# A change to a kernel

A Trainium2 kernel in raw Bass. Each change is traced through the code before it is run; then its result is given, and at the end why.

## The inputs

From the reference program:

~~~python
kernel_name = 'mk_decoder_postln_d2_seqx_r4_0fb831'
~~~

The reference program's inputs, by name, type and shape:

~~~text
x: float32 [8, 256, 256]
ctx_1024: float32 [8, 256, 256]
L0_attn_Wq: float32 [256, 256]
L0_attn_Wk: float32 [256, 256]
L0_attn_Wv: float32 [256, 256]
L0_attn_Wo: float32 [256, 256]
L0_attn_bo: float32 [256]
L0_attn_ln_g: float32 [256]
L0_attn_ln_b: float32 [256]
L0_attn_q_gamma: float32 [64]
L0_attn_k_gamma: float32 [64]
L0_xattn_wq_w: float32 [256, 1024]
L0_xattn_wq_b: float32 [1024]
L0_xattn_wk_w: float32 [256, 1024]
L0_xattn_wk_b: float32 [1024]
L0_xattn_wv_w: float32 [256, 1024]
L0_xattn_wv_b: float32 [1024]
L0_xattn_mk: float32 [1, 128, 1024]
L0_xattn_mv: float32 [1, 128, 1024]
L0_xattn_wo_w: float32 [1024, 256]
L0_xattn_wo_b: float32 [256]
L0_ffn_gamma: float32 [256]
L0_ffn_beta: float32 [256]
L0_ffn_Wr: float32 [256, 8]
L0_ffn_br: float32 [8]
L0_ffn_W1: float32 [8, 256, 1024]
L0_ffn_b1: float32 [8, 1024]
L0_ffn_W2: float32 [8, 1024, 256]
L0_ffn_b2: float32 [8, 256]
L1_attn_A_log: float32 [256, 16]
L1_attn_D: float32 [256]
L1_attn_dt_proj_w: float32 [256, 64]
L1_attn_dt_proj_b: float32 [256]
L1_attn_x_proj_w: float32 [64, 256]
L1_attn_B_proj_w: float32 [16, 256]
L1_attn_C_proj_w: float32 [16, 256]
L1_xattn_Wq: float32 [256, 256]
L1_xattn_bq: float32 [256]
L1_xattn_Wk: float32 [256, 256]
L1_xattn_bk: float32 [256]
L1_xattn_Wv: float32 [256, 256]
L1_xattn_bv: float32 [256]
L1_xattn_Wo: float32 [256, 256]
L1_xattn_bo: float32 [256]
L1_ffn_Wg: float32 [256, 8]
L1_ffn_Wu: float32 [8, 256, 512]
L1_ffn_Wd: float32 [8, 512, 256]
L1_ffn_W1: float32 [256, 512]
L1_ffn_W2: float32 [512, 256]
~~~

## The kernel

This version passes the check below. Parts that the changes do not touch are left out, as marked.

~~~python
import concourse.bass as bass
from concourse import mybir
from contextlib import ExitStack
ALU = mybir.AluOpType
ACT = mybir.ActivationFunctionType
AX = mybir.AxisListType
TOP_K = 2
SLOTS = 256
LN_EPS = 1e-5
RMS_EPS = 1e-8
SCALE = 64 ** -0.5
DT_MIN, DT_MAX = 0.001, 0.1
def attention_layers(nc, sems, x_in, ctx_in, x, empty, w):
    fp32, fp32r = mybir.dt.float32, mybir.dt.float32r
    B, S, D = x_in.shape
    HX, MEM = 16, w["mvx"].shape[0]
    P0, PX = 2, HX // 2
    ND, KD = S // 128, D // 128
# ... lines 19 to 28 left out
    with ctx:
        def sb(n, shape, dt=fp32):
            return ctx.enter_context(nc.sbuf_tensor(f"a_{n}", shape, dt))
# ... lines 32 to 34 left out
        def pair_of(n, shape):
            return [sb(n + part, shape, fp32r) for part in ("_high", "_low")]
# ... lines 37 to 79 left out
        mv = {n: sb(f"mv_{n}", [128, ND, 2]) for n in ("x", "x1", "xo")}
# ... lines 81 to 84 left out
        ps = [ctx.enter_context(nc.psum_tensor(f"a_ps{n}", [128, 512], fp32)) for n in range(8)]
        ps_s, PT_BANK, LAST_PT_BANK = ps[0:3], 3, 4
        rows = lambda b: x[:, ND * b:ND * b + ND, :]
        tok = lambda s: slice(s * 128, s * 128 + 128)
# ... lines 89 to 93 left out
        pt_bank = lambda n: ps[PT_BANK if n < NS // 2 else PT_BANK + n % 2]
# ... lines 95 to 99 left out
            return (v - lag) // 4 if v >= lag and (v - lag) % 4 == 0 and (v - lag) // 4 < UNITS // 4 else None
        JOBS_AT = {}
        def put(v, kind, b, part=0, parts=1):
            if 0 <= b < B:
                JOBS_AT.setdefault(v, []).append((kind, b, part, parts))
        for t in range(-3, B + 3):
# ... lines 106 to 114 stand in the diff
            v = NS + UX * i
            for at, kind, b in ((0, "k6", i), (1, "k7", i), (2, "q3", i), (11, "q4", i), (16, "q5", i), (16, "ctxT", i + 1), (17, "q6", i),
                                (18, "q7", i), (19 if i >= 0 else 17, "x1T", i + 1), (19, "k0", i + 1), (20, "k1", i + 1), (21, "k2", i + 1), (22, "k3", i + 1),
                                (23, "k4", i + 1), (24, "q0", i + 1), (29, "q1", i + 1), (30, "k5", i + 1), (31, "q2", i + 1)):
                put(v + at, kind, b)
            for p in range(PX):
                put(v + 3 + p, "ox", i - 1, p, PX)
            for s in range(ND):
                for part in range(KD):
                    put(v + 12 + 2 * s + part, f"v{s}1", i, part, KD)
# ... lines 125 to 131 stand in the diff
        for v in range(FIRST, END):
            m = pair_at(v, V_LAG)
            for kind, b, part, parts in JOBS_AT.get(v, []) + ([("pv", m, 0, 1)] if m is not None else []):
                if part == 0:
                    if kind in FIXED and v <= SHARED_TO:
                        bank = FIXED[kind]
# ... lines 138 to 146 left out
                if part == parts - 1 and kind != "pv":
# ... lines 148 to 151 left out
        LAST_IN_PT_BANK = max(b for kind, b in BANK if kind == "pv" and BANK[kind, b] == LAST_PT_BANK)
        CHUNKS = [("wo0", 0, 2)] + [("wk", c, 5 + 3 * c) for c in range(4)] + [("mk", c, 16 + 2 * c) for c in range(2)] \
            + [("wv", c, 20 + 3 * c) for c in range(4)] + [("wq", c, 34 + 3 * c) for c in range(4)] + [("wox", c, NS + 18 + 2 * c) for c in range(4)]
        CHUNK_AT = {v: (n, name, c) for n, (name, c, v) in enumerate(CHUNKS)}
        SPLIT_DONE = {name: n + 1 for n, (name, c, v) in enumerate(CHUNKS)}
# ... lines 157 to 183 left out
        def wait_drained(eng, job):
            kind, b = job
            if kind == "pv":
                eng.wait_ge(o_split, b + 1)
            elif kind == "xnT":
                eng.wait_ge(high, HIGH[job] + 1)
            elif kind in ("qk0", "qk1"):
                eng.wait_ge(qk_normed, 2 * b + int(kind[2]) + 1)
            elif kind in ("qkT0", "qkT1"):
                eng.wait_ge(qk_low, 2 * b + int(kind[3]) + 1)
            elif kind == "vs":
                eng.wait_ge(vs_ready, b + 1)
            elif kind == "oself":
# ... lines 197 to 219 left out
        with nc.Block() as block:
# ... lines 221 to 254 left out
            def _(pool):
# ... lines 256 to 265 left out
                def take_root(name, b):
                    pool.wait_ge(ln_var[name], b + 1)
                    nc.gpsimd.tensor_scalar(root[name][:], mv[name][:, :, 1], LN_EPS, None, ALU.add).then_inc(ln_eps[name], 1)
                    pool.wait_ge(ln_eps[name], b + 1)
                    nc.gpsimd.tensor_tensor(root[name][:], root[name][:], minus_half[:], ALU.pow).then_inc(ln_root[name], 1)
                def low_rows(b):
                    pool.wait_ge(high, HIGH["xnT", b] + 1)
                    nc.gpsimd.tensor_tensor(xT[1][:], xnf[:], xT[0][:], ALU.subtract).then_inc(xT_low, 1)
                def add_bias(b, bias, done):
                    nc.gpsimd.tensor_tensor(rows(b), rows(b), bias[:].unsqueeze(1).to_broadcast([128, ND, D]), ALU.add).then_inc(done, 1)
                for v in range(FIRST, END):
# ... lines 277 to 281 left out
                    if r == 4 and 0 <= t + 3 < B:
                        take_root("x", t + 3)
                    if r == 5 and 0 <= t - 2 < B:
                        take_root("x1", t - 2)
# ... lines 286 to 294 left out
                    if r == 13 and 0 <= i - 1 < B:
                        take_root("xo", i - 1)
                    if v - 1 in CHUNK_AT:
                        n, name, c = CHUNK_AT[v - 1]
                        pool.wait_ge(w_high, n + 1)
                        nc.gpsimd.tensor_tensor(chunk_of(name, c, split[name][1]), chunk_of(name, c, staged[name]),
                                                chunk_of(name, c, split[name][0]), ALU.subtract).then_inc(w_low, 1)
            @block.scalar
            def _(act):
                nc.scalar.preload_act_table_set("natural_log_exp_and_others")
                def job(kind, b):
                    act.wait_ge(job_raw, NUMBER[kind, b] + 1)
                    return ps[BANK[kind, b]]
                def drain(kind, b):
                    bank = job(kind, b)
                    if (kind, b) == ("qkT0", 0):
                        act.wait_ge(s_scaled, 1)
                    if kind == "xnT":
# ... lines 313 to 320 left out
                    elif kind in ("qk0", "qk1"):
                        nc.scalar.activation(sq[:, int(kind[2]), :], bank[:], ACT.Square).then_inc(squared, 1)
                    elif kind in ("qkT0", "qkT1"):
                        for n, dst in enumerate((qself, kself)):
# ... lines 325 to 327 left out
                    elif kind == "vs":
# ... lines 329 to 360 left out
                for v in range(FIRST, END):
# ... lines 362 to 368 left out
                    if m is not None:
                        act.wait_ge(o_raw, m + 1)
                        dst = oTs[0][:, m % P0, :] if m < SELF_PAIRS else oT[0][:, m % PX, :]
                        nc.scalar.copy(dst, ps[BANK["pv", m]][:, 0:S]).then_inc(o_high, 1)
# ... lines 373 to 386 left out
            def _(dve):
                def job(kind, b):
                    dve.wait_ge(job_raw, NUMBER[kind, b] + 1)
                    return ps[BANK[kind, b]]
                def first_reader(kind, b):
                    bank = job(kind, b)
                    if kind == "oself":
# ... lines 394 to 398 left out
                    else:
                        s, half = int(kind[1]), int(kind[2])
                        of = slice(half * 512, half * 512 + 512)
                        nc.vector.tensor_tensor(vx[:, s, of], bank[:], bvx[:, of], ALU.add).then_inc(vx_ready, 1)
                def low_part(kind, b):
                    dve.wait_ge(high, HIGH[kind, b] + 1)
                    bank = ps[BANK[kind, b]]
                    if kind in ("qkT0", "qkT1"):
                        of = tok(int(kind[3]))
                        for n, dst in enumerate((qself, kself)):
                            last = nc.vector.scalar_tensor_tensor(dst[1][:, b % 2, :, of], bank[:, 256 * n:256 * n + 256].rearrange("p (m s) -> p m s", m=P0),
                                                                  qkg[:, n:n + 1], dst[0][:, b % 2, :, of], ALU.mult, ALU.subtract)
                        last.then_inc(qk_low, 1)
                    elif kind == "ctxT":
                        nc.vector.tensor_tensor(cT[1][:], by_kd(bank[:]), cT[0][:], ALU.subtract).then_inc(c_low, 1)
                    elif kind == "x1T":
                        nc.vector.tensor_tensor(xT[1][:], by_kd(bank[:]), xT[0][:], ALU.subtract).then_inc(x1_low, 1)
                    elif kind[0] == "k":
                        p = int(kind[1])
                        nc.vector.scalar_tensor_tensor(ks[1][:, p, 0:S], bank[:, 0:S], bkx[:, p:p + 1], ks[0][:, p, 0:S], ALU.add, ALU.subtract).then_inc(k_low, 1)
                    else:
                        p = int(kind[1])
                        nc.vector.scalar_tensor_tensor(qs[1][:, p % Q_RING, :], bank[:, 0:S], bqx[:, p:p + 1], qs[0][:, p % Q_RING, :],
                                                       ALU.add, ALU.subtract).then_inc(q_low, 1)
                def norm_stats(name, b):
                    for s in range(ND):
                        last = nc.vector.bn_stats(st[name][:, s, :], x[:, ND * b + s, :])
                    last.then_inc(ln_stats[name], 1)
                def norm_aggr(name, b):
                    dve.wait_ge(ln_stats[name], b + 1)
                    for s in range(ND):
                        last = nc.vector.bn_aggr(mv[name][:, s, :], st[name][:, s, :])
                    last.then_inc(ln_var[name], 1)
                def normalise(name, b, dst):
                    dve.wait_ge(ln_root[name], b + 1)
                    for s in range(ND):
                        last = nc.vector.tensor_scalar(dst[:, s, :], x[:, ND * b + s, :], mv[name][:, s, 0:1], root[name][:, s:s + 1], ALU.subtract, ALU.mult)
# ... lines 436 to 446 left out
                def norm_qk(b, s):
                    dve.wait_ge(rms_done, b + 1)
                    bank = ps[BANK[f"qk{s}", b]]
                    nc.vector.tensor_tensor(sq[:, s, :].rearrange("p (h d) -> p h d", d=64), bank[:].rearrange("p (h d) -> p h d", d=64),
                                            rms_root[:, s * 8:s * 8 + 8].unsqueeze(2).to_broadcast([128, 8, 64]), ALU.mult).then_inc(qk_normed, 1)
                for v in range(FIRST, END):
# ... lines 453 to 462 left out
                    if m is not None:
                        dve.wait_ge(o_high, m + 1)
                        parts = [t_[:, m % P0, :] for t_ in oTs] if m < SELF_PAIRS else [t_[:, m % PX, :] for t_ in oT]
                        nc.vector.tensor_tensor(parts[1], ps[BANK["pv", m]][:, 0:S], parts[0], ALU.subtract).then_inc(o_split, 1)
# ... lines 467 to 475 left out
                    for kind, b in DONE_AT.get(v, []):
                        if kind[0] == "o" or kind[0:2] in ("v0", "v1"):
                            first_reader(kind, b)
                        elif kind in WITH_HIGH and kind != "xnT":
# ... lines 480 to 483 left out
                    if 0 <= t + 3 < B:
                        b = t + 3
                        if r == 2:
                            dve.wait_ge(x_loaded[b], 16)
                            norm_stats("x", b)
                        if r == 3:
                            norm_aggr("x", b)
                        if r == 6:
                            if b >= 1:
                                dve.wait_ge(job_raw, NUMBER["xnT", b - 1] + 1)
                            normalise("x", b, xn)
                    if 0 <= t - 2 < B:
                        b = t - 2
                        if r == 4:
                            dve.wait_ge(x1_sum, b + 1)
                            norm_stats("x1", b)
# ... lines 500 to 504 left out
                    if 0 <= i < B:
                        if r == 12:
                            dve.wait_ge(xo_sum, i + 1)
                            norm_stats("xo", i)
# ... lines 509 to 518 left out
                    if v == FIRST + 7:
                        dve.wait_ge(qkv_high, 1)
                        nc.vector.tensor_tensor(wqkv[1], staged["wqkv"], wqkv[0], ALU.subtract).then_inc(qkv_low, 1)
                dve.wait_ge(ln_done["xo"], B)
            @block.tensor
            def _(pe):
# ... lines 525 to 537 left out
                def scores(u):
# ... lines 539 to 549 left out
                    for a, b in ((0, 0), (1, 0), (0, 1)):
                        for h in range(2):
                            of = slice(64 * h, 64 * h + 64)
# ... lines 553 to 569 left out
                def weighted_values(m):
# ... lines 571 to 573 left out
                    if BEFORE["pv", m] is not None:
                        wait_drained(pe, BEFORE["pv", m])
# ... lines 576 to 582 left out
                    for k in range(kx):
                        for h in range(2):
                            last = nc.tensor.matmul(ps[BANK["pv", m]][64 * h:64 * h + 64, 0:S], vals[:, k, p * 128 + 64 * h:p * 128 + 64 * h + 64],
                                                    pT[:, m % 2, h, k, :], start=(k == 0), stop=(k == kx - 1))
                    last.then_inc(o_raw, 1)
                def run_job(kind, b, part, parts):
                    bank = ps[BANK[kind, b]]
                    if part == 0 and BEFORE[kind, b] is not None:
                        wait_drained(pe, BEFORE[kind, b])
                    if kind == "xnT":
                        pe.wait_ge(ln_done["x"], b + 1)
                        last = transposed(bank, xn)
                    elif kind == "vs":
# ... lines 596 to 599 left out
                    elif kind in ("qk0", "qk1"):
                        s = int(kind[2])
                        last = product(bank[:], [(both(xT, lambda t: t[:, k, tok(s)]), both(wqkv, lambda t: t[:, k, 0:2 * D])) for k in range(KD)])
                    elif kind in ("qkT0", "qkT1"):
# ... lines 604 to 607 left out
                    elif kind == "oself":
# ... lines 609 to 618 left out
                    elif kind == "ox":
                        pe.wait_ge(o_split, SELF_PAIRS + PX * b + part + 1)
                        pe.wait_ge(w_low, SPLIT_DONE["wox"])
                        for s in range(ND):
                            last = product(bank[:, s * D:s * D + D], [(both(oT, lambda t: t[:, part, tok(s)]), both(wox, lambda t: t[:, part, :]))],
                                           start=(part == 0 and s == 0), stop=(part == PX - 1 and s == ND - 1))
# ... lines 625 to 633 left out
                    else:
                        s, half, k = int(kind[1]), int(kind[2]), part
# ... lines 636 to 638 left out
                    if part == parts - 1:
# ... lines 640 to 654 left out
def moe_layer(nc, block, sems, name, x, x_out, ready, arrivals, carried, early_loads, w_router, b_router, ln_rows, w_up, b_up, w_down, b_down, table, results, act, shared, renorm):
    fp32, fp32r, i32, u32 = mybir.dt.float32, mybir.dt.float32r, mybir.dt.int32, mybir.dt.uint32
    D = x.shape[2]
# ... lines 658 to 671 left out
    AHEAD = 3 if FT > 4 else 2
    X_STEP = FT - 2
    assert X_STEP > FT - 1 - AHEAD and (shared or 3 < FT - AHEAD)
    GROUP = 4
    GROUPS = TT // GROUP
# ... lines 677 to 684 stand in the diff
    columns = lambda j: 128 * parts_of(j)
    half_at = lambda j: 2 * ORDER[j - TILES_SHARED] if parts_of(j) == 2 else DOUBLES + ORDER[j - TILES_SHARED]
    transfers = lambda j, bufs: 16 * sum(parts_of(i) for i in range(TILES_SHARED, j + 1) if i % bufs == j % bufs)
    single = lambda n: n >= shared and parts_of(n - shared + TILES_SHARED) == 1
    split_weights = lambda n: not single(n)
# ... lines 690 to 714 left out
    with ctx:
        def sb(n, shape, dt=fp32):
            return ctx.enter_context(nc.sbuf_tensor(f"{name}_{n}", shape, dt))
# ... lines 718 to 733 left out
        ones = sb("ones", [128, 128])
# ... lines 735 to 738 left out
        stats = sb("stats", [128, TT, 6])
        mv = sb("mv", [128, TT, 2])
        rstd = sb("rstd", [128, TT])
        xT_r = sb("xT_r", [128, 2, KD, 256 if shared else 128])
        prob = carried["logits"] if shared else sb("prob", [128, TT, E])
        red = sb("red", [128, TT])
# ... lines 745 to 815 left out
        ps = [ctx.enter_context(nc.psum_tensor(f"{name}_ps{n}", [128, 512], fp32)) for n in range(8)]
        ps_h, ps_t, ps_r = ps[0:4], ps[6], ps[7] if shared else ps[3]
        ps_ct = ps[7][:, D:2 * D]
        ps_lg, ps_rank, ps_tot, ps_id = ps_r[:, 0:TT * E], ps_r[:, TT * E:2 * TT * E], ps_r[:, 2 * TT * E:3 * TT * E], ps_r[:, 3 * TT * E:3 * TT * E + COLS]
        ps_wt = ps[7][:, 0:2 * COLS].rearrange("p (v n) -> p v n", v=2)
        ps_hid = [ps[r][:, 0:SLOTS] for r in range(RING)]
        ps_y = [ps[4 + b][:].rearrange("p (s d) -> p s d", s=2) for b in range(2)]
# ... lines 823 to 841 left out
        def make_low(op, n, c, done):
            wb = n % W_SETS
            op(chunk(c, (w1s[wb][1], w2s[wb][1])), chunk(c, arrived(n)),
               chunk(c, (w1s[wb][0], w2s[wb][0])), ALU.subtract).then_inc(done, 1)
# ... lines 846 to 854 left out
        s_var = sem("s_var"); s_rstd = sem("s_rstd"); s_double = sem("s_double")
# ... lines 856 to 858 left out
        w_high = sem("w_high"); w_low_pool = sem("w_low_pool"); w_low_dve = sem("w_low_dve"); bias_ready = sem("bias_ready"); min_ready = sem("min_ready")
        h_raw = sem("h_raw"); h_act = sem("h_act"); h_high = sem("h_high"); h_high_act = sem("h_high_act"); h_split = sem("h_split"); h_whole = sem("h_whole"); h_used = sem("h_used")
        y_copied = sem("y_copied")
        s_wt = sem("s_wt"); s_by_number = sem("s_by_number"); s_low_hot = sem("s_low_hot"); s_numbers = sem("s_numbers"); s_from = sem("s_from"); s_by_weight = sem("s_by_weight"); s_weights = sem("s_weights"); s_pool = sem("s_pool"); weighted = sem("weighted"); landed = [sem(f"landed{b}") for b in range(Y_BUFS)]; b1_loaded = [sem(f"b1_loaded{b}") for b in range(B_BUFS)]
        s_sum = sem("s_sum")
        if arrivals is None:
# ... lines 865 to 874 stand in the diff
        def _(sp):
            rows_ready(sp)
            if ln_rows is not None:
                for n in range(2):
                    sp.dma_start(bcast[:, n, :], ln_rows[n].partition_broadcast(128)).then_inc(s_rows[n], 16)
            if not shared:
# ... lines 881 to 910 left out
            for g in range(GROUPS):
                t = slice(g * GROUP, (g + 1) * GROUP)
# ... lines 913 to 933 left out
            if arrivals is not None:
                for part, done in zip(arrived_parts, arrived_sems):
                    sp.dma_start(arrived_rows[:, part], result_rows[:, part]).then_inc(done, 16)
            else:
                for n, part in enumerate(PARTS):
                    sp.dma_start(fin[:, part], result_rows[:, part]).then_inc(s_fin[n], 16)
                for n, part in enumerate(PARTS):
                    if n < LAST:
                        sp.wait_ge(s_norm, n + 1)
                    else:
                        sp.wait_ge(s_ended, 1)
                    sp.dma_start(by_tile(x_out)[:, part, :], x[:, part, :]).then_inc(s_out, 16)
                sp.wait_ge(s_out, 16 * len(PARTS))
        @block.gpsimd
        def _(pool):
# ... lines 949 to 956 left out
            nc.gpsimd.memset(ones[:], 1.0).then_inc(s_gconst, 1)
# ... lines 958 to 971 left out
            nc.gpsimd.affine_select(out=tri[:], in_=ones[:], compare_op=ALU.is_gt, fill=0.0, base=0,
# ... lines 973 to 980 left out
            def link(ins):
                chain[0] += 1
                ins.then_inc(s_pool, 1)
                pool.wait_ge(s_pool, chain[0])
            def slot_weights():
# ... lines 986 to 988 left out
                link(nc.gpsimd.tensor_tensor(wt_low[:], by_choice, wt_high[:], ALU.subtract))
                pool.wait_ge(s_numbers, 1)
                for part, values in enumerate((wt_high, wt_low)):
                    value = values[:].rearrange("p k t -> p (k t)").unsqueeze(2).to_broadcast([128, PAIRS, COLS])
                    link(nc.gpsimd.tensor_tensor(digits[:, :, part, :], high_hot, value, ALU.mult))
# ... lines 994 to 1000 left out
            def destinations():
# ... lines 1002 to 1004 left out
                link(nc.gpsimd.tensor_tensor(pad[:], dump[:], pad[:], ALU.subtract))
                link(nc.gpsimd.tensor_tensor(pad[:], pad[:], row_f[:], ALU.subtract))
# ... lines 1007 to 1044 left out
            if arrivals is None:
                link(nc.gpsimd.memset(minus_half[:], -0.5))
                for n, part in enumerate(PARTS[:LAST]):
                    pool.wait_ge(s_mv, n + 1)
                    link(nc.gpsimd.tensor_scalar(rstd[:, part], mv[:, part, 1], LN_EPS, None, ALU.add))
                    link(nc.gpsimd.tensor_tensor(rstd[:, part], rstd[:, part], minus_half[:, 0:part.stop - part.start], ALU.pow))
                    link(nc.gpsimd.tensor_scalar(shift[:, part], mv[:, part, 0], -1.0, None, ALU.mult))
                    nc.gpsimd.tensor_tensor(shift[:, part], shift[:, part], rstd[:, part], ALU.mult).then_inc(s_shift, 1)
        @block.scalar
        def _(act_e):
            rows_ready(act_e)
            def take_root(cols, count):
                act_e.wait_ge(s_var, count)
                nc.scalar.activation(rstd[:, cols], rstd[:, cols], ACT.Sqrt).then_inc(s_rstd, 1)
# ... lines 1059 to 1069 left out
            def scale_row(t):
# ... lines 1071 to 1073 left out
                nc.scalar.activation(xn_of(t), xn_of(t), ACT.Copy, scale=rstd[:, t:t + 1]).then_inc(s_scaled, 1)
            for g in range(GROUPS if not shared else 0):
                if ln_rows is not None and g == 0:
                    take_root(slice(0, GROUP), 1)
                    for t in range(GROUP):
                        scale_row(t)
                for t in range(g * GROUP, (g + 1) * GROUP):
# ... lines 1081 to 1084 left out
                    if ln_rows is not None and t + GROUP < TT:
                        if t % GROUP == 0:
                            take_root(slice((g + 1) * GROUP, (g + 2) * GROUP), g + 2)
# ... lines 1088 to 1153 left out
            for j in range(TILES):
# ... lines 1155 to 1157 left out
                    elif j + 1 < TILES:
                        hidden(j + 1, ft + AHEAD - FT)
                    if new_weights(j + LOOK):
                        high_part(weights_of(j + LOOK), j + LOOK, ft)
                    if rows_at(j, ft) is not None:
                        split_x_high(rows_at(j, ft))
# ... lines 1164 to 1173 stand in the diff
                    last.then_inc(s_norm, 1)
                act_e.wait_ge(s_norm, LAST)
        @block.vector
        def _(dve):
            rows_ready(dve)
            chain, norms = [0], [0]
            def link(ins):
                chain[0] += 1
                ins.then_inc(s_dve, 1)
                dve.wait_ge(s_dve, chain[0])
            def norm_stats(cols):
                group = range(cols.start, cols.stop)
                for t in group:
                    last = nc.vector.bn_stats(stats[:, t, :], x[:, t, :])
                link(last)
                for t in group:
                    last = nc.vector.bn_aggr(mv[:, t, :], stats[:, t, :])
                link(last)
                nc.vector.tensor_scalar(rstd[:, cols], mv[:, cols, 1], LN_EPS, None, ALU.add).then_inc(s_var, 1)
            def inverse_root(cols, done=None):
                norms[0] += 1
                dve.wait_ge(s_rstd, norms[0])
                taken = nc.vector.reciprocal(rstd[:, cols], rstd[:, cols])
# ... lines 1197 to 1200 left out
            for g in range(GROUPS):
# ... lines 1202 to 1204 left out
                if ln_rows is not None:
                    norm_stats(slice(g * GROUP, (g + 1) * GROUP))
                    if g == 0:
                        dve.wait_ge(s_rows[0], 16)
                    for t in range(g * GROUP, (g + 1) * GROUP):
                        nc.vector.scalar_tensor_tensor(xn_of(t), x[:, t, :], mv[:, t, 0:1], bcast[:, 0, :], ALU.subtract, ALU.mult).then_inc(s_centred, 1)
                    inverse_root(slice(g * GROUP, (g + 1) * GROUP), s_inverse)
            def softmax_scores():
# ... lines 1213 to 1222 left out
                link(nc.vector.tensor_reduce(red[:], prob[:], AX.X, ALU.max))
                nc.vector.tensor_tensor(prob[:], prob[:], red[:].unsqueeze(2).to_broadcast([128, TT, E]), ALU.subtract).then_inc(s_soft, 1)
            def probabilities():
# ... lines 1226 to 1228 left out
                link(nc.vector.tensor_reduce(red[:], prob[:], AX.X, ALU.add))
                link(nc.vector.reciprocal(red[:], red[:]))
                link(nc.vector.tensor_tensor(prob[:], prob[:], red[:].unsqueeze(2).to_broadcast([128, TT, E]), ALU.mult))
# ... lines 1232 to 1239 left out
            def choices():
                nc.vector.tensor_copy(topf[:], topi[:, :, 0:2])
                link(nc.vector.tensor_tensor(wsum[:], top[:, :, 0], top[:, :, 1], ALU.add))
                if renorm:
                    link(nc.vector.reciprocal(red[:], wsum[:]))
                    nc.vector.tensor_tensor(wt[:], top[:, :, 0:2], red[:].unsqueeze(2).to_broadcast([128, TT, 2]), ALU.mult).then_inc(s_wt, 1)
# ... lines 1246 to 1253 left out
            def counts():
# ... lines 1255 to 1258 left out
                link(nc.vector.tensor_tensor(tot[:], incl[:], tot[:], ALU.subtract))
            pairs_end, singles_end, paired, to_pair, to_single = [cnt[:, 2 + n, :] for n in range(5)]
            def tile_bounds():
# ... lines 1262 to 1265 left out
                nc.vector.tensor_tensor_scan(pairs_end, ones[:, 0:E], cnt[:, 0, :], 0.0, ALU.mult, ALU.add)
                nc.vector.tensor_tensor_scan(singles_end, ones[:, 0:E], cnt[:, 1, :], 0.0, ALU.mult, ALU.add)
                link(nc.vector.tensor_scalar(paired, cnt[:, 0, :], 256.0, None, ALU.mult))
                nc.vector.tensor_scalar(to_single, singles_end, -128.0, 128.0 * HALVES, ALU.mult, ALU.add)
                link(nc.vector.scalar_tensor_tensor(to_pair, pairs_end, 256.0, paired, ALU.mult, ALU.subtract))
                link(nc.vector.scalar_tensor_tensor(to_single, pairs_end, -256.0, to_single, ALU.mult, ALU.add))
            def tile_experts():
                for n, (end, place) in enumerate(((pairs_end, pairs_to), (singles_end, singles_to))):
# ... lines 1274 to 1310 left out
            def low_digits(c):
                n = slice(c * PAIRS // 4, (c + 1) * PAIRS // 4)
# ... lines 1313 to 1368 left out
            def split_x(j):
# ... lines 1370 to 1372 left out
                nc.vector.tensor_tensor(xT[:, b, 1], view, xT[:, b, 0], ALU.subtract).then_inc(xT_split, 1)
# ... lines 1374 to 1379 left out
            def split_hidden(j, ft):
                number, half, wb = weights_of(j)
                n, r, of = j * FT + ft, ft % RING, slice(0, columns(j))
# ... lines 1383 to 1410 left out
                if b_up is not None:
                    nc.vector.scalar_tensor_tensor(hs[1][:, r, of], hid, nb1[:, wb, ft:ft + 1], hs[0][:, r, of], ALU.add, ALU.subtract).then_inc(h_split, 1)
                else:
                    nc.vector.tensor_tensor(hs[1][:, r, of], hid, hs[0][:, r, of], ALU.subtract).then_inc(h_split, 1)
# ... lines 1415 to 1473 left out
                        split_x(rows_at(j, ft))
                if not routed(j):
                    add_shared(j)
            if b_down is not None:
                dve.wait_ge(s_sum, TT)
# ... lines 1479 to 1501 stand in the diff
        def _(pe):
            rows_ready(pe)
            pe.sem_inc(xT_raw, 2)
            pe.sem_inc(h_used, FT + 1)
            if shared:
# ... lines 1507 to 1509 left out
            def constant(e):
                pe.wait_ge(s_ctp, 1)
                pe.wait_ge(s_ctw[e % CT_RING], (e // CT_RING + 1) * 16)
                for ft in range(FT):
                    c = slice(ft % 4 * 32, ft % 4 * 32 + 32)
# ... lines 1515 to 1525 left out
            def occupy(count):
                for n in range(count):
                    nc.tensor.matmul(ps[5][:, 0:D], ident[:], bcast[:, 1, :], start=True, stop=True)
# ... lines 1529 to 1556 left out
            def count_slots():
# ... lines 1558 to 1561 left out
                nc.tensor.matmul(ps_tot, ones[:], hot_cols, start=True, stop=True).then_inc(s_cnt, 1)
# ... lines 1563 to 1569 left out
            def constant_rows():
                pe.wait_ge(s_parts, 1)
                nc.tensor.matmul(ps_ct, share[:], ct_parts[:], start=True, stop=False)
                nc.tensor.matmul(ps_ct, ones[0:E, :], b2s[:], start=False, stop=True).then_inc(s_ctr, 1)
# ... lines 1574 to 1602 left out
            def up(j, ft):
                number, half, wb = weights_of(j)
                n = j * FT + ft
                of = slice(ft * 128, (ft + 1) * 128)
# ... lines 1607 to 1656 left out
            for j in range(TILES):
                for ft in range(FT):
# ... lines 1659 to 1665 left out
                        weights_by_slot()
                    if rows_at(j, ft) is not None:
                        transposes(rows_at(j, ft))
                    if ft + AHEAD < FT:
                        up(j, ft + AHEAD)
                    elif j + 1 < TILES:
# ... lines 1672 to 1683 stand in the diff
                    last.then_inc(s_summed, 1)
    return last_landed
def state_space_and_linear_layers(nc, block, sems, used_sems, x, arrivals, carried, early, S, w, ctx_in, lw):
    fp32 = mybir.dt.float32
    TT, D = x.shape[1:]
# ... lines 1689 to 1692 left out
    CH, NB, TC = T // W, W // S, W // 128
# ... lines 1694 to 1697 left out
    assert arrived_parts == [slice(0, 2), slice(2, 4)] + [slice(c * TC, c * TC + TC) for c in range(1, CH)]
    LAST = CH - 1
# ... lines 1700 to 1705 left out
    with ctx:
        def sb(n, shape, dt=fp32):
            return ctx.enter_context(nc.sbuf_tensor(f"s_{n}", shape, dt))
# ... lines 1709 to 1722 left out
        stats = {z: sb(f"stats_{z}", [128, TC, 6]) for z in "yz"}
        mv = {z: sb(f"mv_{z}", [128, TC, 2]) for z in "yz"}
        rstd = {z: sb(f"rstd_{z}", [128, TC]) for z in "yz"}
# ... lines 1726 to 1737 left out
        xnT = sb("xnT", [128, 2, KD, S])
# ... lines 1739 to 1754 left out
        cols = lambda c: slice(c % 2 * W, (c % 2 + 1) * W)
# ... lines 1756 to 1765 left out
        def router_jobs_at(u):
            return [(job, u // N - behind) for job, behind in [ROUTER_JOBS[u % N]] if 0 <= u // N - behind < LAST - 1] if u % N in ROUTER_JOBS else []
# ... lines 1768 to 1771 left out
        SEQS, ND = T // S, S // 128
# ... lines 1773 to 1781 left out
        JOBS += [f"{j}.{LAST}" for j in BEHIND_JOBS.values()] + [f"{j}.{LAST - 1}" for j in ("G0", "G1", "H")]
        NUMBER = {j: i for i, j in enumerate(JOBS)}
        on_dve = lambda j: j[0] in "DZ"
        COUNT = {j: sum(on_dve(m) == on_dve(j) for m in JOBS[:i + 1]) for j, i in NUMBER.items()}
# ... lines 1786 to 1798 left out
        s_stats, s_var, s_eps, s_rstd, s_mean, s_shift, s_norm = [{z: sem(f"{n}_{z}") for z in "yz"} for n in ("stats", "var", "eps", "rstd", "mean", "shift", "norm")]
# ... lines 1800 to 1830 left out
        def _(pool):
# ... lines 1832 to 1840 left out
            def arrived_root(n):
                cols = arrived_parts[n]
                pool.wait_ge(m_var, n + 1)
                nc.gpsimd.tensor_scalar(rstd_m[:, cols], mv_m[:, cols, 1], LN_EPS, None, ALU.add).then_inc(m_eps, 1)
# ... lines 1845 to 1852 left out
            def add_arrived(n, choice, half):
                cols = slice(arrived_parts[n].start + 2 * half, arrived_parts[n].start + 2 * half + 2)
# ... lines 1855 to 1860 left out
            def last_root(i):
                z, cols = "yz"[i // 2], slice(i % 2 * 2, i % 2 * 2 + 2)
                pool.wait_ge(f_var, i + 1)
                nc.gpsimd.tensor_scalar(rstd[z][:, cols], mv[z][:, cols, 1], LN_EPS, None, ALU.add).then_inc(f_eps, 1)
                pool.wait_ge(f_eps, i + 1)
                nc.gpsimd.tensor_tensor(rstd[z][:, cols], rstd[z][:, cols], minus_half[:, 0:2], ALU.pow).then_inc(f_root, 1)
# ... lines 1867 to 1873 left out
            def inverse_root(c, z):
                pool.wait_ge(s_var[z], c + 1)
                if c >= 1:
                    pool.wait_ge(s_norm[z], c)
                nc.gpsimd.tensor_scalar(rstd[z][:], mv[z][:, :, 1], LN_EPS, None, ALU.add).then_inc(s_eps[z], 1)
                nc.gpsimd.tensor_scalar(shift[z][:], mv[z][:, :, 0], -1.0, None, ALU.mult).then_inc(s_mean[z], 1)
                pool.wait_ge(s_eps[z], c + 1)
                nc.gpsimd.tensor_tensor(rstd[z][:], rstd[z][:], minus_half[:], ALU.pow).then_inc(s_rstd[z], 1)
                pool.wait_ge(s_rstd[z], c + 1)
                pool.wait_ge(s_mean[z], c + 1)
                nc.gpsimd.tensor_tensor(shift[z][:], shift[z][:], rstd[z][:], ALU.mult).then_inc(s_shift[z], 1)
# ... lines 1885 to 1893 left out
            def low_part(n):
                pool.wait_ge(carried["high"], n + 1)
                of = lambda up, down: chunk_of(n, up, down)
                nc.gpsimd.tensor_tensor(of(carried["up_parts"][1], carried["down_parts"][1]), of(carried["up"], carried["down"]),
                                        of(carried["up_parts"][0], carried["down_parts"][0]), ALU.subtract).then_inc(carried["low"], 1)
# ... lines 1899 to 1940 left out
            add_bias(LAST, 0)
            add_bias(LAST, 1)
# ... lines 1943 to 1945 left out
        def _(act):
# ... lines 1947 to 1985 left out
            def normalise(c, z):
                act.wait_ge(s_shift[z], c + 1)
                for t in range(TC):
                    last = nc.scalar.activation(x[:, c * TC + t, :], x[:, c * TC + t, :], ACT.Identity, bias=shift[z][:, t:t + 1], scale=rstd[z][:, t:t + 1])
                last.then_inc(s_norm[z], 1)
# ... lines 1991 to 1995 left out
            def columns_again(c, half):
                b = taken(f"X{half}.{c}")
                nc.scalar.copy(xnT[:, half], b.rearrange("p (k s) -> p k s", k=KD)).then_inc(j_act, 1)
# ... lines 1999 to 2033 left out
            def router_columns(c, half):
                b = taken(f"G{half}.{c}")
                nc.scalar.copy(xnT[:, half], b.rearrange("p (k s) -> p k s", k=KD)).then_inc(j_act, 1)
# ... lines 2037 to 2108 left out
            for half in range(2):
                of = slice(half * S, half * S + S)
                nc.scalar.copy(halves(ysum[:, LAST % 2, :])[:, :, of], halves(y_ps[:])[:, :, of]).then_inc(y_copied, 1)
            for job in BEHIND_JOBS.values():
                behind(LAST, job)
            for job in ("G0", "G1", "H"):
                router(job, LAST - 1)
        @block.vector
        def _(dve):
# ... lines 2118 to 2137 left out
            def row_statistics(c, z):
# ... lines 2139 to 2141 left out
                for t in range(TC):
                    last = nc.vector.bn_stats(stats[z][:, t, :], x[:, c * TC + t, :])
                last.then_inc(s_stats[z], 1)
                dve.wait_ge(s_stats[z], c + 1)
                for t in range(TC):
                    last = nc.vector.bn_aggr(mv[z][:, t, :], stats[z][:, t, :])
                last.then_inc(s_var[z], 1)
# ... lines 2149 to 2160 left out
            def arrived_statistics(n):
# ... lines 2162 to 2166 left out
                for t in group:
                    last = nc.vector.bn_stats(stats_m[:, t, :], x[:, t, :])
# ... lines 2169 to 2173 left out
            def normalise_arrived(n):
                dve.wait_ge(m_root, n + 1)
                for t in range(arrived_parts[n].start, arrived_parts[n].stop):
                    last = nc.vector.tensor_scalar(x[:, t, :], x[:, t, :], mv_m[:, t, 0:1], rstd_m[:, t:t + 1], ALU.subtract, ALU.mult)
                last.then_inc(m_norm, 1)
            def last_statistics(i):
                z, half = "yz"[i // 2], i % 2
                if z == "y":
                    dve.wait_ge(j_act, COUNT[f"Y{half}.{LAST}"])
                    dve.wait_ge(s_shift["y"], LAST)
                else:
                    dve.wait_ge(j_dve, COUNT[f"Z{half}.{LAST}"])
                    dve.wait_ge(s_shift["z"], LAST)
                for t in (2 * half, 2 * half + 1):
                    last = nc.vector.bn_stats(stats[z][:, t, :], x[:, LAST * TC + t, :])
                last.then_inc(f_stats, 1)
                dve.wait_ge(f_stats, i + 1)
                for t in (2 * half, 2 * half + 1):
                    last = nc.vector.bn_aggr(mv[z][:, t, :], stats[z][:, t, :])
                last.then_inc(f_var, 1)
            def last_normalise(i):
                z, half = "yz"[i // 2], i % 2
                dve.wait_ge(f_root, i + 1)
                for t in (2 * half, 2 * half + 1):
                    last = nc.vector.tensor_scalar(x[:, LAST * TC + t, :], x[:, LAST * TC + t, :], mv[z][:, t, 0:1], rstd[z][:, t:t + 1], ALU.subtract, ALU.mult)
# ... lines 2199 to 2267 left out
        def _(pe):
# ... lines 2269 to 2306 left out
            def rows_back(c, half):
                bank = start(f"Y{half}.{c}")
                pe.wait_ge(y_copied, c + 1 + half * (c == LAST))
# ... lines 2310 to 2315 left out
            def columns_again(c, half):
                bank, b = start(f"X{half}.{c}"), 2 * c + half
                if c < LAST:
                    pe.wait_ge(s_norm["y"], c + 1)
# ... lines 2320 to 2333 left out
            def router_columns(c, half):
                bank, b = start(f"G{half}.{c}"), 2 * c + half
                pe.wait_ge(s_norm["z"], c + 1)
# ... lines 2337 to 2458 left out
    FT, D = w_down.shape[2], w_down.shape[3]
# ... lines 2460 to 2467 left out
def decoder(nc, a, out):
    fp32 = mybir.dt.float32
    B, S, D = a["x"].shape
# ... lines 2471 to 2483 left out
    with nc.sbuf_tensor("tokens", [128, T // 128, D], fp32) as tokens:
        attention_layers(nc, sems, a["x"], a["ctx"], tokens, tables, a)
        layer_ends()
        with nc.Block() as block:
            with ExitStack() as ctx:
# ... lines 2489 to 2492 left out
                ctx.enter_context(nc.sbuf_tensor("rest", [128, T // 128 * TOP_K * D - carried["floats"]], fp32))
# ... lines 2494 to 2498 left out
                arrivals = (arrived, [slice(0, 2), slice(2, 4), slice(4, 8), slice(8, 12), slice(12, 16)], [nc.alloc_semaphore(f"arrived{n}") for n in range(5)])
# ... lines 2500 to 2502 left out
                rows_done = state_space_and_linear_layers(nc, block, sems, expert_sems, tokens, arrivals, carried, (early, last_landed), S, a, a["ctx"], {n[2:]: t for n, t in a.items() if n.startswith("l_")})
                moe_layer(nc, block, sems, "m1", tokens, flat(out), rows_done, None, carried, None, a["wr1"], None, None, a["up1"], None, a["down1"], None,
                          tables[1], results[1], ACT.Gelu, True, True)
def kernel(**inputs):
# ... lines 2507 to 2510 left out
    def tiles(a):
# ... lines 2512 to 2543 left out
~~~

## The check

Each version is built for the chip and then run in the instruction-level simulator with its race detector on. The run must end, and the outputs must be finite and agree with the reference within bounds. A version can fail by a data race, a semaphore race, a deadlock, NaN or inf, wrong values, a read of memory that it has not written, or a refusal by the build. The simulator fills memory that was never written with NaN and refuses most reads of bytes that still belong to an earlier tile.

## Change 1, to the kernel above

~~~diff
--- before.py
+++ after.py
@@ -106,9 +106,9 @@
             v = U0 * t
             put(v, "xnT", t + 2)
             put(v + 2, "oself", t - 2)
+            put(v + 4, "vs", t + 2)
             put(v + 4, "qkT0", t + 1)
             put(v + 5, "qkT1", t + 1)
-            put(v + 5, "vs", t + 2)
             put(v + 6, "qk0", t + 2)
             put(v + 7, "qk1", t + 2)
         for i in range(-1, B + 1):
@@ -125,7 +125,7 @@
                     put(v + 25 + 2 * s + part, f"v{s}0", i + 1, part, KD)
         FIRST, END = -24, UNITS + 18
         NUMBER, BANK, BEFORE, HIGH, DONE_AT = {}, {}, {}, {}, {}
-        FIXED = {"qk0": 6, "qkT0": 6, "qk1": 7, "qkT1": 7, "xnT": 5, "vs": 5, "oself": 5, "pv": LAST_PT_BANK}
+        FIXED = {"qk0": 6, "qkT0": 6, "qk1": 7, "qkT1": 7, "xnT": 5, "vs": 5, "oself": LAST_PT_BANK, "pv": LAST_PT_BANK}
         WITH_HIGH = ("xnT", "qkT0", "qkT1", "ctxT", "x1T") + tuple(f"k{p}" for p in range(PX)) + tuple(f"q{p}" for p in range(PX))
         last_in, order, busy_to = {}, {5: -3, 6: -2, 7: -1}, {}
         HELD_TO, SHARED_TO = NS - 10, NS - 8
@@ -677,8 +677,8 @@
     ENDS = (0, 2, 5, TT // 2, TT // 2 + 3, TT - 2, TT)
     PARTS = [slice(a, b) for a, b in zip(ENDS, ENDS[1:])]
     LAST = len(PARTS) - 1
-    SUMMED_ON_PE = [(n, PARTS[n].start) for n in range(1, LAST)]
-    bank_summed = {t + i: (k, i) for k, (n, t) in enumerate(SUMMED_ON_PE) for i in range(2)}
+    SUMMED_ON_PE = {n: range(part.start, part.stop - 1) for n, part in enumerate(PARTS)}
+    BANK_OF_PART = {0: (7, 0), LAST: (7, 1), **{n: (n - 1, 0) for n in range(1, LAST)}}
     PAIRS = 2 * TT
     routed = lambda j: j >= TILES_SHARED
     parts_of = lambda j: 2 if not routed(j) or ORDER[j - TILES_SHARED] < DOUBLES else 1
@@ -865,10 +865,12 @@
             s_fin = [sem(f"s_fin{n}") for n in range(len(PARTS))]; s_ended = sem("s_ended"); s_shift = sem("s_shift"); s_norm = sem("s_norm"); s_mv = sem("s_mv"); s_summed = sem("s_summed")
             s_out = sem("s_out")
         def summed(t):
-            if t not in bank_summed:
-                return x[:, t, :]
-            bank, half = bank_summed[t]
-            return ps[bank][:, half * D:half * D + D]
+            for n, tiles in SUMMED_ON_PE.items():
+                if t in tiles:
+                    bank, half = BANK_OF_PART[n]
+                    half += t - tiles.start
+                    return ps[bank][:, half * D:half * D + D]
+            return x[:, t, :]
         last_landed = [(landed[j % Y_BUFS], transfers(j, Y_BUFS)) for j in range(TILES - Y_BUFS, TILES)]
         by_tile = lambda a: a.rearrange("(t p) d -> p t d", p=128)
         @block.sync
@@ -1164,10 +1166,10 @@
                 if routed(j):
                     result(j)
             if arrivals is None:
-                for n, part in enumerate(PARTS):
-                    if n == LAST:
-                        take_root(part, 1)
-                        break
+                nc.scalar.activation(red[:, 0:1], ones[:, 0:1], ACT.Sqrt)
+                for n, part in enumerate(PARTS[:LAST]):
+                    if n == LAST - 1:
+                        take_root(PARTS[LAST], 1)
                     act_e.wait_ge(s_shift, n + 1)
                     for t in range(part.start, part.stop):
                         last = nc.scalar.activation(x[:, t, :], summed(t), ACT.Identity, bias=shift[:, t:t + 1], scale=rstd[:, t:t + 1])
@@ -1479,23 +1481,24 @@
             if arrivals is None:
                 for n, part in enumerate(PARTS):
                     dve.wait_ge(s_fin[n], 16)
-                    own = slice(part.start + 2 if part.start in bank_summed else part.start, part.stop)
+                    own = part.stop - 1
                     for choice in range(2):
                         link(nc.vector.tensor_tensor(x[:, own, :], x[:, own, :], fin[:, own, choice, :], ALU.add))
-                    if n == LAST:
-                        norm_stats(part)
-                        break
-                    if part.start in bank_summed:
-                        dve.wait_ge(s_summed, bank_summed[part.start][0] + 1)
-                    for t in range(part.start, part.stop):
+                    nc.vector.bn_stats(stats[:, own, :], x[:, own, :])
+                    dve.wait_ge(s_summed, n + 1)
+                    for t in SUMMED_ON_PE[n]:
                         last = nc.vector.bn_stats(stats[:, t, :], summed(t))
                     link(last)
                     for t in range(part.start, part.stop):
                         last = nc.vector.bn_aggr(mv[:, t, :], stats[:, t, :])
-                    last.then_inc(s_mv, 1)
+                    if n < LAST:
+                        last.then_inc(s_mv, 1)
+                    else:
+                        link(last)
+                        nc.vector.tensor_scalar(rstd[:, part], mv[:, part, 1], LN_EPS, None, ALU.add).then_inc(s_var, 1)
                 inverse_root(PARTS[LAST])
                 for t in range(PARTS[LAST].start, TT):
-                    last = nc.vector.tensor_scalar(x[:, t, :], x[:, t, :], mv[:, t, 0:1], rstd[:, t:t + 1], ALU.subtract, ALU.mult)
+                    last = nc.vector.tensor_scalar(x[:, t, :], summed(t), mv[:, t, 0:1], rstd[:, t:t + 1], ALU.subtract, ALU.mult)
                 last.then_inc(s_ended, 1)
                 dve.wait_ge(s_ended, 1)
         @block.tensor
@@ -1672,12 +1675,12 @@
                         up(j + 1, ft + AHEAD - FT)
                     down(j, ft)
             if arrivals is None:
-                for n in range(34):
+                for n in range(30):
                     nc.tensor.matmul(ps[6][:, 0:128], ident[:], ident[:], start=True, stop=True)
                 pe.wait_ge(y_shared, TILES_SHARED)
-                for n, first in SUMMED_ON_PE:
+                for n, tiles in SUMMED_ON_PE.items():
                     pe.wait_ge(s_fin[n], 16)
-                    for t in (first, first + 1):
+                    for t in tiles:
                         addends = (x[:, t, :], fin[:, t, 0, :], fin[:, t, 1, :])
                         for i, rows_of in enumerate(addends):
                             last = nc.tensor.matmul(summed(t), ident[:], rows_of, start=(i == 0), stop=(i == len(addends) - 1))
~~~

### Trace

1. The diff, hunk by hunk.
 - Attention jobs: "vs" moves from `v + 5` to `v + 4`, ahead of qkT0.
 - `FIXED`: "oself" moves from bank 5 to bank `LAST_PT_BANK` = 4, beside "pv".
 - `SUMMED_ON_PE`: now all parts, each all but its last tile. `BANK_OF_PART` puts parts 0 and LAST in bank 7.
 - `summed(t)`: new lookup.
 - ScalarE tail: a dummy Sqrt writes `red[:, 0:1]` from `ones[:, 0:1]`; `take_root(PARTS[LAST], 1)` moves before part LAST-1.
 - VectorE tail: `own` becomes one tile, `s_summed` is awaited for every part, and the last part goes through the same statistics code as the others, with its own ending.
 - TensorE tail: 30 warming matmuls instead of 34, then sums for every part.

2. Numbers. `arrivals` ends at 16, so TT = 16 and ENDS = (0, 2, 5, 8, 11, 14, 16). The parts are 0:2, 2:5, 5:8, 8:11, 11:14, 14:16, with LAST = 5. SUMMED_ON_PE gives {0: [0], 1: [2, 3], 2: [5, 6], 3: [8, 9], 4: [11, 12], 5: [14]}. The banks are part 0 (7, half 0), parts 1 to 4 in banks 0 to 3 with halves 0 and 1, and part 5 (7, half 1). `ps_y` fits `s=2` halves of D in 512 columns, so D = 256 and each half stays in its bank. No range is empty, so `last` is defined in every trip.

3. Attention bank 4. With B = 8, P0 = 2 and four units per pair, U0 = 8 and NS = 64. `SHARED_TO` = 56. Oself stands at 8t + 2: 50 for t = 6 is fixed to bank 4, while 58 for t = 7 is allotted dynamically. Could oself be the last user of bank 4, while `LAST_IN_PT_BANK` counts only "pv"? Pairs come every 4 units, so one falls in 51..56 after the oself at 50. That pv is issued later on TensorE and, if `BEFORE` holds the bank's previous job, waits for oself first. The maximum over pv therefore covers it.

4. Could oself and pv in one bank form a cycle? TensorE runs `wait_drained(pe, BEFORE["pv", m])`; VectorE first takes the pair (`dve.wait_ge(o_high, m + 1)`) and then the jobs in `DONE_AT`. If both fell in the same VectorE trip, pv would wait for a drain queued behind its own split. That needs `O_LAG` and the `DONE_AT` offset. Those lines are left out, so no finding rests on it. In the other direction, oself needs the o_split of its batch's pairs anyway, so waiting for an earlier pv adds little.

5. "vs" at 8t + 4 in bank 5. Its predecessor there is now xnT at 8t, two users instead of three. xnT is drained through `high`, and the Pool's `low_rows` waits the same `HIGH["xnT", b]`. `NUMBER` and `DONE_AT` are generated in the loop over `v`, so the numbering follows the new order. The body of the vs job is left out.

6. TensorE sums. `pe.wait_ge(y_shared, TILES_SHARED)` precedes all of them, so x holds the shared additions for tiles 0 and 14 as for the others. `s_fin[n]` is awaited at 16 on a semaphore of its own, one DMA each: the full increment, which the Trainium skill's DMA page says means all data landed. `s_summed` reaches 1 to 6 in part order; VectorE waits n + 1 = 1..6. TensorE waits for nothing from the VectorE tail, so no cycle forms.

7. Bank 7 before the tail. `ps_r` and `ps_wt` lie there and were read during routing. Are those reads over when part 0 writes? The last double tile's `down` uses hidden halves from VectorE (`h_split`) and ScalarE, later in those queues than the routing work. The exact wait lines are left out, but the dependence is through data.

8. Bank 7 shared by parts 0 and 5. Each group starts with `start=(i == 0)`. Part 5's start clears written bits over the bank, not data. Part 0's three matmuls have been issued by then, matmuls complete in order, and none accumulates there afterwards. So summed(0) keeps its values.

9. Can TensorE write half 1 while VectorE or ScalarE reads half 0? The PSUM page of the Trainium skill says two engines in one bank × quadrant collide even on disjoint columns. TensorE waits only `s_fin[5]`; nothing printed waits for part 0's bn_stats or for `s_norm` 1. So no semaphore orders these, nor VectorE's reads of summed(14) against ScalarE's read of summed(0). The bytes are disjoint: columns 0:256 and 256:512.

10. How near in time are they? SP issues the six `fin` loads in order. Parts 1 to 4 carry 3 tiles × 2 × 256 × 4 B × 128 = 786,432 B each, roughly 2 µs apiece at the DMA rates stated. Part 5's sum therefore follows part 0's by about 8 µs if the loads pace it. Part 0's bn_stats comes right after `s_summed` 1, and ScalarE's read comes after three or four small Pool operations. The two accesses are well apart on that schedule. A conflict is possible only if the loads bunch up, or if order is demanded for whole banks rather than bytes.

11. VectorE. `own = part.stop - 1` is 1, 4, 7, 10, 13, 15, none summed on TensorE. `x[:, own, :]` and `fin[:, own, choice, :]` are both [128, 256]. Both additions are linked before `bn_stats` on that tile. Its result is read by `bn_aggr` after `link(last)` on a later instruction in VectorE's FIFO queue. For part 5, bn_aggr is linked, then `rstd` gets `s_var` = 1; `ln_rows` is None for this layer, so no earlier norm counted there, and `norms` becomes 1. Each instruction has at most one PSUM tensor, and scalars come from SBUF.

12. ScalarE. At n = 4 `take_root` waits `s_var` 1, which VectorE gives after part 5 with no need of ScalarE. `s_norm` still rises five times, and SP waits 1..5 and then `s_ended`. Writing `x[:, t, :]` over TensorE's source follows `s_shift` → `s_mv` → `s_summed`. The last VectorE tensor_scalar writes x[:, 14] after `s_summed` 6. No cycle and no overwrite.

13. The dummy Sqrt. Does its write to `red` race with VectorE? Its last printed read, making `wt` with `s_wt`, leads to the slot weights used by the routed results, and ScalarE is past its last `result(j)`. `ones` is written by the Pool memset with `s_gconst` and used by the counts, again long before. The value is never read back; sqrt(1) is finite.

14. Weighing. Slices, counts, part order and operands all close. The riskiest new access is TensorE's write of part 5 into bank 7 beside readers of part 0. It closes for bytes through the halves of `ps[bank][:, half * D:half * D + D]`, and in time by the four loads between, not by a semaphore. Next comes the unseen placement of oself against pv. A pass is the likelier forecast; a bank conflict would be the first way to fail.

Verdict before the run: it passes the check (chance of passing: 66 in 100).

### Result

The version failed with a data race.

~~~text
PsumBankConflict: PSUM bank conflict (core 0): PE WRITE(m1_ps7) and the earlier Activation READ(m1_ps7) both use PSUM bank 7, partitions 0-31, and nothing orders them: the earlier instruction is Activation instruction #1942 and engine PE is only synchronized with Activation instructions through #1940.
Prior Instruction I-22066 : ACT Activation wait:S[m1_s_shift]>=1 out=[dt.float32@tokens_set:[[4096, 128], [1, 256]]] in=[dt.float32@m1_ps7_set:[[512, 128], [1, 256]], dt.float32@m1_shift_set:[[16, 128], [1, 1]], dt.float32@m1_rstd_set:[[16, 128], [1, 1]], 0] func=ActivationFunctionType.Identity 
Current Instruction I-24753 :  PE Matmult wait:S[m1_s_fin5]>=16 out=[dt.float32@m1_ps7_set+256:[[512, 128], [1, 256]]] in=[dt.float32@tokens_set+3584:[[4096, 128], [1, 256]], dt.float32@carried_ident_set:[[128, 128], [1, 128]]] start_tensor_calc=True stop_tensor_calc=False tile_size=(128, 128) tile_position=(0, 0) 
~~~

## Trying a fix

Step 9 found this: TensorE's part 5 write to bank 7 waits only for `s_fin[5]`, while ScalarE #1942 reads `summed(0)` there. `BANK_OF_PART` set it off. This repair orders part 5's write after part 0's readers; `s_norm` 1 also covers VectorE's `bn_stats`, through `s_shift` and `s_mv`.

~~~diff
--- before.py
+++ after.py
@@ -1681,4 +1681,6 @@
                 for n, tiles in SUMMED_ON_PE.items():
                     pe.wait_ge(s_fin[n], 16)
+                    if n == LAST:
+                        pe.wait_ge(s_norm, 1)
                     for t in tiles:
                         addends = (x[:, t, :], fin[:, t, 0, :], fin[:, t, 1, :])
~~~

The wait puts part 5's matmuls after ScalarE's read of `summed(0)` and after VectorE's statistics. VectorE's reads of `summed(14)` follow through `s_summed` 6. The new risk is a cycle, but `s_norm` 1 needs only `s_summed` 1, issued earlier on TensorE, and ScalarE reaches part 0 before `take_root`. No count changes. What remains is a second conflict behind the first, in the last part's path, which closes on reading. Chance of passing: 90 in 100.

The patched version passed the check.

The run confirms that the added wait clears the conflict and closes no cycle; the patched version was not run on a chip. It cures the fault, giving up only the overlap of part 5's sum with part 0's statistics and normalisation. The cause's "waits only for `s_fin[5]`" is too narrow: `y_shared` and the earlier `s_fin[n]` waits precede it. The attention hunks were not tested alone.

## Why change 1 failed

The deciding rule, in the message and on the Trainium skill's PSUM page, goes by bank and 32-partition quadrant, so disjoint columns do not help.

Before the change only parts 1 to 4 were summed in banks, one bank each, and parts 0 and 5 stayed in `x`, so no two parts shared a bank.

A chip would be harmed whenever the accesses overlap: the PSUM page gives `PSUM_COLLISION`, status 1004 and wrong read data. Whether this kernel's timing makes them overlap is not run.

The trace in hindsight. Step 9 reached the exact pair and the rule, and wrote "no semaphore orders these". Step 10 then set that aside with "The two accesses are well apart on that schedule", and step 14 let it close "in time by the four loads between". An estimate of about 8 µs was taken as an order. Step 9 is too wide in one place: only VectorE's `bn_stats` of `summed(14)` was unordered against ScalarE's read of `summed(0)`. VectorE's last `tensor_scalar` follows `s_rstd` in `inverse_root`, which ScalarE raises after part 0.

The six `fin` loads carry separate semaphores, and the Trainium skill's DMA page says completion is not FIFO per issuing engine. If several land close together or out of order, the loads do not space the sums. The check asks for an order, so distance in time does not count.

Step 6 used TensorE's lack of waits on the VectorE tail only to exclude a cycle; in the failing version TensorE likewise waits for nothing from ScalarE's tail. The bank 4 sharing of steps 3 and 4 remains unchanged in the patched version, which passed.

To carry over. When a change places a second accumulation in a PSUM bank that another engine still reads, find the semaphore wait, direct or through a chain, that puts the write after every other engine's earlier access to that bank in the quadrants it writes, whatever the columns; load timing does not replace it.
